# A change to a kernel

A Trainium2 kernel in raw Bass. Each change is traced through the code before it is run; then its result is given, and at the end why.

## The inputs

From the reference program:

~~~python
kernel_name = 'mk_flamingo_gated_d1_seqx_r4_ce8df3'
~~~

The reference program's inputs, by name, type and shape:

~~~text
x: float32 [4, 512, 512]
ctx_1024: float32 [4, 512, 256]
g_xattn: float32 [1]
g_ffn: float32 [1]
L0_xattn_in_proj_w: float32 [512, 256]
L0_xattn_conv_w: float32 [512, 4]
L0_xattn_conv_b: float32 [512]
L0_xattn_x_proj_w: float32 [48, 512]
L0_xattn_dt_proj_w: float32 [512, 16]
L0_xattn_dt_proj_b: float32 [512]
L0_xattn_A_log: float32 [512, 16]
L0_xattn_D: float32 [512]
L0_ffn_gate_w: float32 [16, 512]
L0_ffn_w13: float32 [16, 704, 512]
L0_ffn_w2: float32 [16, 512, 352]
L0_ffn_sw13: float32 [1408, 512]
L0_ffn_sw2: float32 [512, 704]
~~~

## The kernel

This version passes the check below. Parts that the changes do not touch are left out, as marked.

~~~python
from contextlib import ExitStack
import concourse.bass as bass
from concourse import mybir
F32 = mybir.dt.float32
F32R = mybir.dt.float32r
I32 = mybir.dt.int32
U32 = mybir.dt.uint32
ALU = mybir.AluOpType
ACT = mybir.ActivationFunctionType
AX = mybir.AxisListType
P = 128
NB, L, H = 4, 512, 512
DM, DI, DS, DR, DC = 256, 512, 16, 16, 4
J = DI // P
TC = L // P
KC = DM // P
E, TOPK, I = 16, 6, 352
NX = E + 2
# ... lines 19 to 23 left out
ROW = H + NX + 2
TOKENS = NB * L
TT = TOKENS // P
NS = 2 * TT
NR = TOPK * TT + E
NT = NS + NR
LISTS = TT * TOPK // 4
# ... lines 31 to 40 left out
ACT_WORK = {1: [("inproj", "pre", 0)], 2: [("inproj", "pre", 1)], 3: [("inproj", "pre", 2)], 4: [("inproj", "pre", 3)],
            6: [("rstd", "both", 0)], 7: [("silu", "pre", 0), ("siluz", "own", 0)],
# ... lines 43 to 45 left out
DVE_WORK = {0: [("y", "epi", 0)], 1: [("inproj", "pre", 0), ("yz", "epi", 0)], 2: [("inproj", "pre", 1), ("yt", "epi", 0)],
            3: [("inproj", "pre", 2), ("yt", "epi", 1)], 4: [("inproj", "pre", 3), ("yt", "epi", 2), ("yt", "epi", 3)],
            5: [("stats2", "epi", 0), ("stats", "own", 0)], 6: [("nmr", "own", 0), ("norm", "epi", 0)],
# ... lines 49 to 59 left out
def batch_steps(work, b):
    first, last = isinstance(b, int) and b < 1, isinstance(b, int) and b >= NB - 1
    scanned = not isinstance(b, int) or 0 <= b < NB
    out = []
    for n in range(DS):
        if scanned:
            out.append(("step", b, n))
        for kind, whose, i in work.get(n, ()):
# ... lines 68 to 71 left out
            elif scanned or (whose == "both" and not (isinstance(b, int) and b < 0)):
# ... lines 73 to 76 left out
def stage_a(eng, work, handlers, between=None, after_scans=None):
# ... lines 78 to 85 left out
    with eng.Fori(1, NB - 1) as b:
        run(b)
    run(NB - 1)
    if after_scans:
        after_scans()
    run(NB)
def mamba_moe(nc, x, ctxT, g_x, g_f, inT, convw, convb, xpT, dtwT, dtb, alog, dvec,
              gateT, wall, ident_d, iota_d, tri_d, ones_d, reset_d, steps_d, tile_d, ids_d, trash_d, out):
    rows_d = nc.dram_tensor("token_rows", (TOKENS + P, ROW), F32, kind="Internal").ap()
    acc_d = nc.dram_tensor("sums", (TOKENS + P, H), F32, kind="Internal").ap()
    list_d = nc.dram_tensor("token_lists", (P * NR, 1), I32, kind="Internal").ap()
    c_d = nc.dram_tensor("c_rows", (NB, DS, L), F32, kind="Internal").ap()
    x_rows = x.rearrange("b (c p) h -> b p c h", p=P)
    acc_v = acc_d[0:TOKENS, :].rearrange("(b c p) h -> b p c h", p=P, c=TC)
    rows_v = rows_d[0:TOKENS, :].rearrange("(b c p) h -> b p c h", p=P, c=TC)
    with ExitStack() as ctx:
        def alloc(stack, name, shape, dt=F32):
            return stack.enter_context(nc.sbuf_tensor(name, shape, dt))
        def sem(name):
            return ctx.enter_context(nc.semaphore(name))
        banks = [ctx.enter_context(nc.psum_tensor(f"bank{i}", [P, 512], F32)) for i in range(8)]
        ysum, dbu, misc = banks[0:4], banks[4:6], banks[6:8]
        ident = alloc(ctx, "ident", [P, P])
        zero = alloc(ctx, "zero", [P, ROW])
        sel = alloc(ctx, "sel", [P, E, TT])
        ids = alloc(ctx, "ids", [P, NT], I32)
        own = alloc(ctx, "own", [P, TT], I32)
        tri = alloc(ctx, "tri", [P, P])
        ones = alloc(ctx, "ones", [P, P])
        reset = alloc(ctx, "reset", [P, E, TT])
# ... lines 116 to 121 stand in the diff
        dA = alloc(mem, "dA", [P, 4, L])
        hs = alloc(mem, "hs", [P, 4, L])
        crow = alloc(mem, "crow", [P, 4, L])
        hc = alloc(mem, "hc", [P, 4, L])
        delta = alloc(mem, "delta", [P, 2, J, L])
        duT = alloc(mem, "duT", [P, 2, TC, DI])
        sw = alloc(mem, "sw", [P, J, L])
        st1 = alloc(mem, "st1", [P, L])
        st2 = alloc(mem, "st2", [P, L])
        ctxt = alloc(mem, "ctxt", [P, KC, L])
        xpad = alloc(mem, "xpad", [P, J, L + 4])
        xd = alloc(mem, "xd", [XP, L])
        iota16 = alloc(mem, "iota16", [P, DS])
        inw = alloc(mem, "inw", [P, KC, DI])
        xpw = alloc(mem, "xpw", [P, J, XP])
        dtw = alloc(mem, "dtw", [DR, DI])
        cw = alloc(mem, "cw", [P, J, DC])
        cb = alloc(mem, "cb", [P, J])
        dtbias = alloc(mem, "dtbias", [P, J])
        dsk = alloc(mem, "dsk", [P, J])
        aneg = alloc(mem, "aneg", [P, J, DS])
        aexp = alloc(mem, "aexp", [P, J, DS])
        gx = alloc(mem, "gx", [P, 1])
        gf = alloc(mem, "gf", [P, 1])
        tgx = alloc(mem, "tgx", [P, 1])
# ... lines 147 to 151 left out
        u = alloc(mem, "u", [P, 2, J, L])
        sz = alloc(mem, "sz", [P, J, L])
# ... lines 154 to 158 left out
        nmr = alloc(mem, "nmr", [P, TC])
        du = alloc(mem, "du", [P, J, L])
        y = du
        btn = alloc(mem, "btn", [P, TC, DS])
        btc = alloc(mem, "btc", [P, TC, DS])
        bst2 = alloc(mem, "bst2", [P, TC, 6])
        bag2 = alloc(mem, "bag2", [P, TC, 2])
        rstd2 = alloc(mem, "rstd2", [P, TC])
        rowb = alloc(mem, "rowb", [P, TC, ROW])
        xlT = alloc(mem, "xlT", [P, TC, HK, P])
        mx = alloc(mem, "mx", [P, TC])
        lgs = alloc(mem, "lgs", [P, TC, E])
        ex = alloc(mem, "ex", [P, TC, E])
        sm = alloc(mem, "sm", [P, TC])
        rsm = alloc(mem, "rsm", [P, TC])
        sc = alloc(mem, "sc", [P, TC, E])
        m8 = alloc(mem, "m8", [P, TC, 8])
        ix = alloc(mem, "ix", [P, TC, 8], U32)
        ixf = alloc(mem, "ixf", [P, TC, 8])
        eq = alloc(mem, "eq", [P, TC, E, TOPK])
        mask = alloc(mem, "mask", [P, TC, E])
        s6 = alloc(mem, "s6", [P, TC])
        r6 = alloc(mem, "r6", [P, TC])
        r6g = alloc(mem, "r6g", [P, TC])
        mem.close()
# ... lines 184 to 190 stand in the diff
        sg = alloc(ctx, "sg", [P, 2, I])
        am = alloc(ctx, "am", [P, 2, IP])
        ah = alloc(ctx, "ah", [P, 2, IP], F32R)
        al = alloc(ctx, "al", [P, 2, IP], F32R)
        ys = alloc(ctx, "ys", [P, 4, H])
        meta = alloc(ctx, "meta", [P, 3, NT], I32)
        gid = alloc(ctx, "gid", [P, 4], I32)
        aid = alloc(ctx, "aid", [P, 4], I32)
        total = alloc(ctx, "total", [P, E, TT])
        before = alloc(ctx, "before", [P, E, TT])
        upto = alloc(ctx, "upto", [P, E, TT])
        over = alloc(ctx, "over", [P, E, TT])
        tiles_e = alloc(ctx, "tiles_e", [P, E])
        one_e = alloc(ctx, "one_e", [P, E])
        end_e = alloc(ctx, "end_e", [P, E])
        first_e = alloc(ctx, "first_e", [P, E])
        rank = alloc(ctx, "rank", [P, E, TT])
        ranki = alloc(ctx, "ranki", [P, E, TT], I32)
        lowi = alloc(ctx, "lowi", [P, E, TT], I32)
        highi = alloc(ctx, "highi", [P, E, TT], I32)
        place = alloc(ctx, "place", [P, E, TT])
        eqb = alloc(ctx, "eqb", [P, TT, TOPK, E])
        posf = alloc(ctx, "posf", [P, TT, TOPK])
        posi = alloc(ctx, "posi", [P, TT * TOPK], I32)
        cur = alloc(ctx, "cur", [P, 4], I32)
# ... lines 216 to 261 left out
        rows_stored = sem("rows_stored")
# ... lines 263 to 267 left out
        gathered = sem("gathered")
        zero_done = sem("zero_done")
        blank_in = sem("blank_in")
        plan_in = sem("plan_in")
# ... lines 272 to 274 left out
        meta_ready = sem("meta_ready")
        counts_read = sem("counts_read")
        pos_ready = sem("pos_ready")
# ... lines 278 to 296 left out
        pad_done = sem("pad_done")
        GATE_STEPS = 15
        N_CONST = 13
        N_PLAN = 8
        PLAN_STEPS = 22
        def at_least(eng, s, v):
            if isinstance(v, int) and v <= 0:
                return
            eng.wait_ge(s, v)
        waited = {e: sem(f"waited_{e}") for e in ("sp", "act", "dve", "pe", "pool")}
        def apart(eng, s, v, who):
            at_least(eng, s, v)
            if not isinstance(v, int):
                eng.sem_inc(waited[who], 1)
        def tile_groups(eng):
            return eng.value_load(fours[0:1, 0:1], min_val=(NS + E) // 4, max_val=NT // 4)
        def tiles_but_12(eng):
            return eng.value_load(fours[0:1, 1:2], min_val=NS + E - 12, max_val=NT - 12)
        block = ctx.enter_context(nc.Block())
        @block.sync
        def _(sp):
            consts = [(ident, ident_d), (iota16, iota_d), (inw, inT.rearrange("(k p) e -> p k e", p=P)),
                      (xpw, xpT.rearrange("(k p) m -> p k m", p=P)), (dtw, dtwT),
                      (cw, convw.rearrange("(j p) c -> p j c", p=P)), (cb, convb.rearrange("(j p) -> p j", p=P)),
                      (dtbias, dtb.rearrange("(j p) -> p j", p=P)), (dsk, dvec.rearrange("(j p) -> p j", p=P)),
                      (aexp, alog.rearrange("(j p) n -> p j n", p=P)), (gw, gateT.rearrange("(k p) e -> p k e", p=P)),
                      (gx, g_x.partition_broadcast(P)), (gf, g_f.partition_broadcast(P))]
            with nc.allow_non_contiguous_dma(reason="per-channel vectors of 512 values"):
                for dst, src in consts:
                    sp.dma_start(dst[:], src).then_inc(const_in, 16)
                sp.wait_ge(zero_done, 1)
# ... lines 328 to 336 stand in the diff
                    apart(sp, full[bank], m + 1, "sp")
                sp.dma_start(ctxt[:], ctxT[bass.ds(q, 1)].rearrange("a (k p) t -> p (a k) t", p=P)).then_inc(ctx_in, 16)
            def xrow_(q, _):
                if not (isinstance(q, int) and q < 2):
                    apart(sp, base_stored, 16 * q, "sp")
                    apart(sp, norm_done, TC * (q - 1), "sp")
                sp.dma_start(xrow[:, bass.ds(q % 2, 1)].rearrange("p a c h -> p (a c) h"),
                             x_rows[bass.ds(q, 1)].rearrange("a p c h -> p (a c) h")).then_inc(xrow_in, 16)
            def xproj(q, _):
                bank, m = use("xproj", 0, q)
                apart(sp, gone[bank], m + 1, "sp")
                sp.dma_start(c_d[bass.ds(q, 1)].rearrange("a n t -> (a n) t"), xd[CP:CP + DS, :]).then_inc(cd_stored, 16)
            def c_row(b, n):
                if n == 0:
                    apart(sp, cd_stored, 16 * (b + 1), "sp")
                apart(sp, hc_done, (b * DS + n - 3) * J, "sp")
                src = c_d[bass.ds(b, 1), n, :].rearrange("a t -> (a t)")
                sp.dma_start(crow[:, n % 4, :], src.partition_broadcast(P)).then_inc(crow_in[n % 4], 16)
            def step(b, n):
                if n + 3 < DS:
                    c_row(b, n + 3)
                elif not (isinstance(b, int) and b == NB - 1):
                    c_row(b + 1, n + 3 - DS)
            def norm(b, _):
                apart(sp, x2_done, TC * (b + 1), "sp")
                sp.dma_start(acc_v[bass.ds(b, 1)].rearrange("a p c h -> p (a c) h"), xrow[:, bass.ds(b % 2, 1)].rearrange("p a c h -> p (a c) h")).then_inc(base_stored, 16)
            def gate(b, _):
                apart(sp, gate_step, GATE_STEPS * (b + 1), "sp")
                apart(sp, norm_done, TC * (b + 1), "sp")
                sp.dma_start(rows_v[bass.ds(b, 1)].rearrange("a p c h -> p (a c) h"), rowb[:]).then_inc(rows_stored, 16)
# ... lines 367 to 372 stand in the diff
            def first_weights():
                sp.wait_ge(summed, NB * DS * J)
                fetch(0)
            stage_a(sp, SP_WORK, {"load": load, "xrow": xrow_, "xproj": xproj, "step": step, "norm": norm, "gate": gate},
                    first_rows, first_weights)
            sp.wait_ge(rows_stored, 16 * (NB + 1))
            sp.wait_ge(base_stored, 16 * (NB + 1))
            sp.wait_ge(norm_done, TC * NB)
            fetch(1)
            fetch(2)
            sp.wait_ge(listed, 16 * TOPK * TT)
            sp.dma_start(ids[:, NS:NT], list_d.rearrange("(p t) a -> p (t a)", p=P)).then_inc(ids_in, 16)
            with sp.Fori(3, NX) as e:
                fetch(e)
            apart(sp, added, 16 * (tiles_but_12(sp) + 12), "sp")
            sp.dma_start(out.rearrange("b s h -> (b s) h"), acc_d[0:TOKENS, :]).then_inc(copied, 16)
            sp.wait_ge(copied, 16)
        @block.scalar
        def _(act):
            act.wait_ge(const_in, 16 * N_CONST)
            nc.scalar.activation(aneg[:], aexp[:], ACT.Exp).then_inc(setup_act, 1)
            nc.scalar.activation(tgx[:], gx[:], ACT.Tanh).then_inc(setup_act, 1)
            nc.scalar.activation(tgf[:], gf[:], ACT.Tanh).then_inc(setup_act, 1)
            act.wait_ge(setup_dve, 1)
            def evacuate(stage, i, q, dst, cols, parts=P):
                bank, m = use(stage, i, q)
                apart(act, full[bank], m + 1, "act")
                nc.scalar.copy(dst, misc[bank][0:parts, 0:cols]).then_inc(gone[bank], 1)
            def rstd_(b, _):
                own = not (isinstance(b, int) and b == NB)
                before = not (isinstance(b, int) and b == 0)
                if own:
                    apart(act, stats_done, b + 1, "act")
                    nc.scalar.activation(lnv[:], bag[:, :, 1], ACT.Ln, bias=eps[:]).then_inc(lnv_done, 1)
                if before:
                    apart(act, bag2_done, b, "act")
                    nc.scalar.activation(lnv2[:], bag2[:, :, 1], ACT.Ln, bias=eps[:]).then_inc(lnv2_done, 1)
                if own:
                    apart(act, lnv_done, b + 1, "act")
                    nc.scalar.activation(rstd[:], lnv[:], ACT.Exp, scale=-0.5).then_inc(rstd_done, 1)
                if before:
                    apart(act, lnv2_done, b, "act")
                    nc.scalar.activation(rstd2[:], lnv2[:], ACT.Exp, scale=-0.5).then_inc(rstd2_done, 1)
            def inproj(q, j):
                at_least(act, conv_done, DC * (J * (q - 1) + j + 1) if not (isinstance(q, int) and q == 0) else 0)
                evacuate("inproj", j, q, xpad[:, j, 3:3 + L], L)
            def silu(q, _):
                for j in range(J):
                    apart(act, conv_done, DC * (J * q + j + 1), "act")
                    uj = u[:, bass.ds(q % 2, 1), j, :].rearrange("p a t -> p (a t)")
                    nc.scalar.activation(uj, uj, ACT.Silu, bias=cb[:, j:j + 1]).then_inc(silu_done, 1)
            def siluz(b, _):
                apart(act, nmr_done, b + 1, "act")
                apart(act, yz_done, J * b, "act")
                for j in range(J):
                    nc.scalar.activation(sz[:, j, :], xrow[:, bass.ds(b % 2, 1), j, :].rearrange("p a t -> p (a t)"),
                                         ACT.Silu, bias=nmr[:, j:j + 1], scale=rstd[:, j:j + 1]).then_inc(siluz_done, 1)
            def xproj(q, _):
                at_least(act, cd_stored, 16 * q)
                if not (isinstance(q, int) and q == 0):
                    bank, m = use("bt", 0, q - 1)
                    act.wait_ge(full[bank], m + 1)
                evacuate("xproj", 0, q, xd[:], L, XP)
# ... lines 436 to 445 left out
            def dut(q, j):
                bank, m = use("dut", j, q)
                apart(act, full[bank], m + 1, "act")
                nc.scalar.copy(duT[:, bass.ds(q % 2, 1), :, j * P:(j + 1) * P].rearrange("p a c t -> p (a c) t"),
                               misc[bank][:].rearrange("p (c t) -> p c t", t=P)).then_inc(gone[bank], 1)
            def step(b, n):
# ... lines 452 to 461 left out
                for t in range(TC):
                    g = nc.scalar.activation(gt[:, n % 2, t, :], duT[:, bass.ds(b % 2, 1), t, :].rearrange("p a t -> p (a t)"),
                                             ACT.Copy, scale=btc[:, t, n:n + 1])
                g.then_inc(g_done, 1)
                for j in range(J):
                    apart(act, scanned, (b * DS + n - 1) * J + j + 1, "act")
                    nc.scalar.activation(dA[:, j, :], delta[:, bass.ds(b % 2, 1), j, :].rearrange("p a t -> p (a t)"),
# ... lines 469 to 475 left out
            def split_high(e, t):
                half = bass.ds((e % 2) * WCOLS, WCOLS)
# ... lines 478 to 480 left out
            def first_weights():
                act.wait_ge(summed, NB * DS * J)
# ... lines 483 to 499 left out
            def y_out(t, s, slot):
                apart(act, down_done, t + 1, "act")
                apart(act, added, 16 * (t - 3), "act")
                nc.scalar.copy(ys[:, bass.ds(slot, 1), :].rearrange("p a h -> p (a h)"), banks[6 + s][:]).then_inc(ys_done, 1)
            def next_weights(t):
                e = act.value_load(meta[0:1, 2, bass.ds(t, 1)], min_val=0, max_val=NX - 1)
                with act.If(e > 0):
                    split_high(e, t)
            act.wait_ge(rows_stored, 16 * (NB + 1))
            act.wait_ge(base_stored, 16 * (NB + 1))
# ... lines 510 to 518 left out
            act.wait_ge(meta_ready, 1)
            groups = tile_groups(act)
            with act.Fori(2, 2 * groups - 1) as i:
                for k in (1, 2):
                    t, s = 2 * i + k, k % 2
                    a_high(t - 1, 1 - s)
                    x_high(t + 1, 1 - s)
                    gate_up(t, s)
                    y_out(t - 1, 1 - s, (t - 1) % 4)
                    next_weights(t)
            last = tiles_but_12(act) + 11
            a_high(last - 1, 0)
            gate_up(last, 1)
            y_out(last - 1, 0, 2)
            next_weights(last)
            a_high(last, 1)
            y_out(last, 1, 3)
        @block.gpsimd
        def _(pool):
            def step(b, n):
                pool.wait_ge(crow_in[n % 4], 16 * (b * (DS // 4) + n // 4 + 1))
                for j in range(J):
                    i = (b * DS + n) * J + j
                    pool.wait_ge(scanned, i + 1)
                    at_least(pool, summed, i - 3)
                    nc.gpsimd.tensor_tensor(hc[:, j, :], hs[:, j, :], crow[:, n % 4, :], ALU.mult).then_inc(hc_done, 1)
            stage_a(pool, {}, {"step": step})
            def split_low(e):
                half = bass.ds((e % 2) * WCOLS, WCOLS)
                apart(pool, wh_done, e + 1, "pool")
                nc.gpsimd.tensor_tensor(wl[:, half], wraw[:], wh[:, half], ALU.subtract).then_inc(wl_done, 1)
            def gather(t, s):
                apart(pool, xt_turned, t - 3, "pool")
                apart(pool, cc_done, t - 3, "pool")
                apart(pool, gathered, 16 * t, "pool")
                nc.gpsimd.tensor_copy(gid[:, s:s + 1], ids[:, bass.ds(t, 1)]).then_inc(gid_done, 1)
                apart(pool, gid_done, t + 1, "pool")
                pool.indirect_dma_start(xt[:, s, :], None, rows_d[:, :], bass.IndirectOffsetOnAxis(ap=gid[:, s:s + 1], axis=0)).then_inc(gathered, 16)
            def add(t, s):
                apart(pool, ys_done, t + 1, "pool")
                apart(pool, added, 16 * t, "pool")
                nc.gpsimd.tensor_copy(aid[:, s:s + 1], ids[:, bass.ds(t, 1)]).then_inc(aid_done, 1)
                apart(pool, aid_done, t + 1, "pool")
                pool.indirect_dma_start(acc_d[:, :], bass.IndirectOffsetOnAxis(ap=aid[:, s:s + 1], axis=0), ys[:, s, :], None,
                                        compute_op=ALU.add).then_inc(added, 16)
            def list_tokens(i, k):
                apart(pool, listed, 16 * 4 * i, "pool")
                nc.gpsimd.tensor_copy(cur[:], posi[:, bass.ds(i * 4, 4)]).then_inc(cur_done, 1)
                apart(pool, cur_done, i + 1, "pool")
                for c in range(4):
                    pool.indirect_dma_start(list_d[:, :], bass.IndirectOffsetOnAxis(ap=cur[:, c:c + 1], axis=0),
                                            own[:, 4 * k + c:4 * k + c + 1], None).then_inc(listed, 16)
            def next_weights(t):
                e = pool.value_load(meta[0:1, 2, bass.ds(t, 1)], min_val=0, max_val=NX - 1)
# ... lines 573 to 594 stand in the diff
                    next_weights(4 * i + k)
                    add(4 * i + k, k)
                    list_tokens(4 * i + k, k)
            for t in range(LISTS, LISTS + 4):
                if t + AHEAD == NS:
                    pool.wait_ge(ids_in, 16)
                gather(t + AHEAD, (t + AHEAD) % 4)
                next_weights(t)
                add(t, t % 4)
            groups = tile_groups(pool)
            with pool.Fori(LISTS // 4 + 1, groups - 2) as i:
                for k in range(4):
                    gather(4 * i + k + AHEAD, (k + AHEAD) % 4)
                    next_weights(4 * i + k)
                    add(4 * i + k, k)
            rest = tiles_but_12(pool) + 4
            for k in range(8):
                if k + AHEAD < 8:
                    gather(rest + k + AHEAD, (k + AHEAD) % 4)
                next_weights(rest + k)
                add(rest + k, k % 4)
        @block.vector
        def _(dve):
            nc.vector.memset(eps[:], LN_EPS)
            nc.vector.memset(one[:], 1.0)
            nc.vector.memset(xpad[:], 0.0).then_inc(setup_dve, 1)
            dve.wait_ge(setup_act, 3)
            nc.vector.tensor_scalar(aneg[:], aneg[:], -1.0, None, ALU.mult).then_inc(setup_dve, 1)
# ... lines 623 to 625 left out
            nc.vector.tensor_scalar(rowb[:, :, H:H + 2], rowb[:, :, H:H + 2], tgf[:, 0:1], None,
                                    ALU.mult).then_inc(setup_dve, 1)
            def stats(q, _):
                apart(dve, xrow_in, 16 * (q + 1), "dve")
                if not (isinstance(q, int) and q == 0):
                    apart(dve, siluz_done, J * q, "dve")
                for c in range(TC):
                    nc.vector.bn_stats(bst[:, c, :], xrow[:, bass.ds(q % 2, 1), c, :].rearrange("p a h -> p (a h)")).then_inc(bst_done, 1)
# ... lines 634 to 637 left out
            def nmr_(q, _):
                dve.wait_ge(rstd_done, q + 1)
                nc.vector.scalar_tensor_tensor(out=nmr[:], in0=bag[:, :, 0], scalar=-1.0, in1=rstd[:],
                                               op0=ALU.mult, op1=ALU.mult).then_inc(nmr_done, 1)
            def inproj(q, j):
# ... lines 643 to 646 left out
                uj = u[:, bass.ds(q % 2, 1), j, :].rearrange("p a t -> p (a t)")
                nc.vector.tensor_scalar(uj, xpad[:, j, 3:3 + L], cw[:, j, 3:4], None, ALU.mult).then_inc(conv_done, 1)
                for k in (2, 1, 0):
                    dve.wait_ge(conv_done, DC * (J * q + j) + 3 - k)
                    nc.vector.scalar_tensor_tensor(out=uj, in0=xpad[:, j, k:k + L], scalar=cw[:, j, k:k + 1], in1=uj,
                                                   op0=ALU.mult, op1=ALU.add).then_inc(conv_done, 1)
            def row(a, q, j):
                return a[:, bass.ds(q % 2, 1), j, :].rearrange("p a t -> p (a t)")
            def dt(q, j):
                bank, m = use("dt", j, q)
                if j == 0:
                    if not (isinstance(q, int) and q < 2):
# ... lines 659 to 662 left out
                nc.vector.tensor_scalar(row(delta, q, j), misc[bank][:], dtbias[:, j:j + 1], None, ALU.add).then_inc(gone[bank], 1)
                dve.wait_ge(gone[bank], m + 1)
                nc.vector.scalar_tensor_tensor(out=du[:, j, :], in0=row(delta, q, j), scalar=-1.0, in1=row(delta, q, j),
                                               op0=ALU.mult, op1=ALU.min).then_inc(nv_done, 1)
            def delta_(q, j):
                i = J * q + j
                dve.wait_ge(sw_done, i + 1)
                nc.vector.tensor_scalar(st1[:], du[:, j, :], 1.0, -1.0, ALU.add, ALU.add).then_inc(st_done, 1)
                dve.wait_ge(st_done, 3 * i + 1)
                nc.vector.tensor_tensor(st2[:], du[:, j, :], st1[:], ALU.subtract).then_inc(st_done, 1)
                dve.wait_ge(st_done, 3 * i + 2)
                nc.vector.tensor_tensor(st1[:], sw[:, j, :], st2[:], ALU.add).then_inc(st_done, 1)
                dve.wait_ge(st_done, 3 * i + 3)
                nc.vector.scalar_tensor_tensor(out=row(delta, q, j), in0=row(delta, q, j), scalar=0.0, in1=st1[:],
                                               op0=ALU.max, op1=ALU.add).then_inc(delta_done, 1)
                apart(dve, delta_done, i + 1, "dve")
                apart(dve, silu_done, J * q + j + 1, "dve")
                nc.vector.tensor_tensor(du[:, j, :], row(delta, q, j), row(u, q, j), ALU.mult).then_inc(du_done, 1)
            def step(b, n):
                for j in range(J):
# ... lines 683 to 686 left out
                    nc.vector.tensor_tensor_scan(hs[:, j, :], dA[:, j, :], dbu[j % 2][:], 0.0,
                                                 ALU.mult, ALU.add).then_inc(scanned, 1)
            def y_(b, _):
                if isinstance(b, int) and b == NB - 1:
# ... lines 691 to 694 left out
                for j in range(J):
                    dve.wait_ge(summed, ((b + 1) * DS - 1) * J + j + 1)
                    nc.vector.scalar_tensor_tensor(out=y[:, j, :], in0=row(u, b, j), scalar=dsk[:, j:j + 1], in1=ysum[j][:],
                                                   op0=ALU.mult, op1=ALU.add).then_inc(y_done, 1)
            def yz(b, _):
                for j in range(J):
                    apart(dve, y_done, J * b + j + 1, "dve")
                    dve.wait_ge(siluz_done, J * b + j + 1)
                    nc.vector.tensor_tensor(y[:, j, :], y[:, j, :], sz[:, j, :], ALU.mult).then_inc(yz_done, 1)
            def yt(b, t):
# ... lines 705 to 707 left out
                nc.vector.scalar_tensor_tensor(out=x2, in0=misc[bank][:], scalar=tgx[:, 0:1],
                                               in1=x2,
                                               op0=ALU.mult, op1=ALU.add).then_inc(gone[bank], 1)
# ... lines 711 to 717 left out
            def norm(b, _):
                apart(dve, rstd2_done, b + 1, "dve")
                apart(dve, rows_stored, 16 * (b + 1), "dve")
                for t in range(TC):
                    nc.vector.tensor_scalar(rowb[:, t, 0:H], row(xrow, b, t), bag2[:, t, 0:1], rstd2[:, t:t + 1],
                                            ALU.subtract, ALU.mult).then_inc(norm_done, 1)
            def gate(b, part):
                done = [part]
                steps = GATE_STEPS * b
                def chained(ins):
                    ins.then_inc(gate_step, 1)
                    done[0] += 1
                    apart(dve, gate_step, steps + done[0], "dve")
                if part == 0:
# ... lines 732 to 734 left out
                    chained(nc.vector.tensor_reduce(mx[:], logits, AX.X, ALU.max))
                    nc.vector.tensor_tensor(lgs[:], logits, mx[:].unsqueeze(2).to_broadcast([P, TC, E]),
                                            ALU.subtract).then_inc(gone[bank], 1)
                    return
                dve.wait_ge(exp_done, b + 1)
                chained(nc.vector.tensor_reduce(sm[:], ex[:], AX.X, ALU.add))
                chained(nc.vector.reciprocal(rsm[:], sm[:]))
                chained(nc.vector.tensor_tensor(sc[:], ex[:], rsm[:].unsqueeze(2).to_broadcast([P, TC, E]), ALU.mult))
                for t in range(TC):
                    ins = nc.vector.max(m8[:, t, :], sc[:, t, :])
                chained(ins)
                for t in range(TC):
                    ins = nc.vector.max_index(ix[:, t, :], m8[:, t, :], sc[:, t, :])
                chained(ins)
                chained(nc.vector.tensor_copy(ixf[:], ix[:]))
                chained(nc.vector.tensor_tensor(
                    eq[:], iota16[:].unsqueeze(1).unsqueeze(3).to_broadcast([P, TC, E, TOPK]),
                    ixf[:, :, 0:TOPK].unsqueeze(2).to_broadcast([P, TC, E, TOPK]), ALU.is_equal))
                chained(nc.vector.tensor_reduce(mask[:], eq[:], AX.X, ALU.add))
                nc.vector.tensor_copy(sel[:, :, bass.ds(b * TC, TC)].rearrange("p e c -> p c e"), mask[:]).then_inc(sel_done, 1)
                nc.vector.tensor_copy(choice[:, bass.ds(b * TC, TC), :], ixf[:, :, 0:TOPK]).then_inc(sel_done, 1)
                chained(nc.vector.tensor_tensor(sc[:], mask[:], sc[:], ALU.mult))
                chained(nc.vector.tensor_reduce(s6[:], m8[:, :, 0:TOPK], AX.X, ALU.add))
                chained(nc.vector.tensor_scalar(s6[:], s6[:], 1e-20, None, ALU.add))
                chained(nc.vector.reciprocal(r6[:], s6[:]))
                chained(nc.vector.tensor_scalar(r6g[:], r6[:], tgf[:, 0:1], None, ALU.mult))
                chained(nc.vector.tensor_tensor(rowb[:, :, H + 2:H + NX], sc[:], r6g[:].unsqueeze(2).to_broadcast([P, TC, E]), ALU.mult))
# ... lines 762 to 764 left out
            dve.wait_ge(rows_stored, 16 * (NB + 1))
            dve.wait_ge(base_stored, 16 * (NB + 1))
            nc.vector.memset(am[:], 0.0).then_inc(pad_done, 1)
            nc.vector.memset(one_e[:], 1.0).then_inc(pad_done, 1)
            dve.wait_ge(pad_done, 2)
            done = [0]
            def chained(ins):
                ins.then_inc(plan_step, 1)
                done[0] += 1
                dve.wait_ge(plan_step, done[0])
            def all_of(a):
                return a.rearrange("p e c -> p (e c)")
            def read_counts():
                dve.wait_ge(plan_in, 16 * N_PLAN)
                dve.wait_ge(counted, 1)
                nc.vector.tensor_copy(all_of(before[:]), banks[1][:, 0:E * TT]).then_inc(counts_read, 1)
                nc.vector.tensor_copy(all_of(total[:]), banks[0][:, 0:E * TT]).then_inc(counts_read, 1)
                dve.wait_ge(counts_read, 2)
                chained(nc.vector.tensor_tensor_scan(all_of(upto[:]), all_of(reset[:]), all_of(total[:]), 0.0, ALU.mult, ALU.add))
            def count_tiles():
                chained(nc.vector.tensor_tensor(over[:], upto[:, :, TT - 1:TT].to_broadcast([P, E, TT]),
                                                steps[:].unsqueeze(1).to_broadcast([P, E, TT]), ALU.is_gt))
                chained(nc.vector.tensor_reduce(tiles_e[:], over[:], AX.X, ALU.add))
                chained(nc.vector.tensor_scalar(tiles_e[:], tiles_e[:], 1.0, None, ALU.max))
                chained(nc.vector.tensor_tensor_scan(end_e[:], one_e[:], tiles_e[:], float(NS), ALU.mult, ALU.add))
                nc.vector.tensor_scalar(lasti[:], end_e[:, E - 1:E], 3.0, None, ALU.add).then_inc(pad_done, 1)
# ... lines 791 to 796 stand in the diff
                chained(nc.vector.tensor_reduce(slot[:], past[:], AX.X, ALU.add))
                chained(nc.vector.tensor_tensor(slot[:], slot[:], tileno[:, 1, :], ALU.add))
                chained(nc.vector.tensor_scalar(meta[:, 0, :], slot[:], 1.0, None, ALU.add))
                chained(nc.vector.tensor_copy(sloti[:], slot[:]))
                chained(nc.vector.tensor_scalar(odd[:], sloti[:], 1, None, ALU.bitwise_and))
# ... lines 802 to 833 stand in the diff
                nc.vector.tensor_tensor(xl[:, s, :], banks[0][:], xh[:, s, :], ALU.subtract).then_inc(xl_done, 1)
            def take_weight(t, s4):
                if isinstance(t, int) and t < 3:
                    e = 1
                else:
                    e = dve.value_load(meta[0:1, 0, bass.ds(t, 1)], min_val=1, max_val=NX)
                apart(dve, gathered, 16 * (t + 1), "dve")
                at_least(dve, am_done, t - 1)
                nc.vector.tensor_copy(cc[:, s4 % 2:s4 % 2 + 1], xt[:, s4, H:H + 1] if isinstance(e, int) else xt[:, s4, bass.ds(H - 1 + e, 1)]).then_inc(cc_done, 1)
            def multiply(t, s):
                dve.wait_ge(sg_done, t + 1)
                dve.wait_ge(cc_done, t + 1)
                at_least(dve, am_turned, t - 1)
                nc.vector.scalar_tensor_tensor(out=am[:, s, 0:I], in0=sg[:, s, :], scalar=cc[:, s:s + 1],
                                               in1=banks[2 + 2 * s][:, 0:I], op0=ALU.mult, op1=ALU.mult).then_inc(am_done, 1)
            def a_low(t, s):
                dve.wait_ge(ah_done, t + 1)
                at_least(dve, down_done, t - 1)
                nc.vector.tensor_tensor(al[:, s, :], banks[5][:, 0:IP], ah[:, s, :], ALU.subtract).then_inc(al_done, 1)
            def tile(t, s4):
                s = s4 % 2
                a_low(t - 1, 1 - s)
                take_weight(t + 1, (s4 + 1) % 4)
                x_low(t + 1, 1 - s)
                multiply(t, s)
            read_counts()
            take_weight(0, 0)
            x_low(0, 0)
            take_weight(1, 1)
            x_low(1, 1)
# ... lines 864 to 873 stand in the diff
                    tile(4 * i + 3 + k, (3 + k) % 4)
            last = tiles_but_12(dve) + 11
            a_low(last - 1, 0)
            multiply(last, 1)
            a_low(last, 1)
        @block.tensor
        def _(pe):
            pe.wait_ge(const_in, 16 * N_CONST)
            def claim(stage, i, q, held=False):
                bank, m = use(stage, i, q)
                if held:
                    apart(pe, gone[bank], m, "pe")
                else:
                    at_least(pe, gone[bank], m)
                return misc[bank], full[bank]
            def inproj(q, j):
                pe.wait_ge(ctx_in, 16 * (q + 1))
                bank, done = claim("inproj", j, q)
                for k in range(KC):
                    mm = nc.tensor.matmul(bank[:], inw[:, k, j * P:(j + 1) * P], ctxt[:, k, :], start=k == 0, stop=k == KC - 1)
                mm.then_inc(done, 1)
            def xproj(q, _):
                pe.wait_ge(silu_done, J * (q + 1))
                bank, done = claim("xproj", 0, q)
                for k in range(J):
                    mm = nc.tensor.matmul(bank[0:XP, :], xpw[:, k, :], u[:, bass.ds(q % 2, 1), k, :].rearrange("p a t -> p (a t)"),
# ... lines 900 to 907 left out
            def bt(q, _):
                bank, done = claim("bt", 0, q, True)
                if not (isinstance(q, int) and q == 0):
# ... lines 911 to 926 left out
            def step(b, n):
                before = (b, n - 1) if n else None if isinstance(b, int) and b == 0 else (b - 1, DS - 1)
                pe.wait_ge(g_done, b * DS + n + 1)
                for j in range(J):
# ... lines 931 to 934 left out
                    if before and j in (1, 2):
                        add_product(*before, j - 1)
            def rest(b, n):
                before = (b, n - 1) if n else None if isinstance(b, int) and b == 0 else (b - 1, DS - 1)
                if before:
                    add_product(*before, 2)
                    add_product(*before, 3)
# ... lines 942 to 971 left out
            stage_a(pe, PE_WORK, {"inproj": inproj, "xproj": xproj, "bt": bt, "dt": dt, "dut": dut, "step": step,
                                 "rest": rest, "yt": yt, "xlt": xlt, "gate": gate, "skip": skip},
                    after_scans=lambda: tail(NB - 1, 0))
            pe.wait_ge(rows_stored, 16 * (NB + 1))
            pe.wait_ge(sel_done, 2 * NB)
            pe.wait_ge(plan_in, 16 * N_PLAN)
            nc.tensor.matmul(banks[1][:, 0:E * TT], tri[:], sel[:].rearrange("p e c -> p (e c)"), start=True, stop=True)
            nc.tensor.matmul(banks[0][:, 0:E * TT], ones[:], sel[:].rearrange("p e c -> p (e c)"), start=True, stop=True).then_inc(counted, 1)
            pe.wait_ge(counts_read, 2)
            def turn_x(t, s):
                apart(pe, gathered, 16 * (t + 1), "pe")
                at_least(pe, xl_done, t)
                for k in range(HK):
                    mm = nc.tensor.transpose(banks[0][:, k * P:(k + 1) * P], xt[:, s, k * P:(k + 1) * P], ident[:])
# ... lines 986 to 1005 left out
            def columns(w, start, size):
                return w[:, start:start + size] if isinstance(start, int) else w[:, bass.ds(start, size)]
# ... lines 1008 to 1016 left out
            def weights_of(t):
                needed = pe.value_load(meta[0:1, 0, bass.ds(t, 1)], min_val=1, max_val=NX)
                apart(pe, wl_done, needed, "pe")
                return pe.value_load(meta[0:1, 1, bass.ds(t, 1)], min_val=0, max_val=WCOLS)
            def tile(t, s4, old, off, more=True):
                s = s4 % 2
                up(t, s, (0, 1), off)
                turn_a(t - 1, 1 - s)
                up(t, s, (2, 3), off)
                if more:
                    turn_x(t + 1, (s4 + 1) % 4)
                down(t - 1, 1 - s, old() if callable(old) else old)
# ... lines 1029 to 1034 left out
            pe.wait_ge(meta_ready, 1)
            groups = tile_groups(pe)
            with pe.Fori(0, groups - 1) as i:
                def old():
                    return pe.value_load(meta[0:1, 1, bass.ds(4 * i + 2, 1)], min_val=0, max_val=WCOLS)
# ... lines 1040 to 1044 left out
            def of_last(k):
                return pe.value_load(meta[0:1, 1, bass.ds(last - k, 1)], min_val=0, max_val=WCOLS)
# ... lines 1047 to 1049 left out
def kernel(**inputs):
# ... lines 1051 to 1069 left out
    reset = np.ones((P, E, TT), np.float32)
    reset[:, :, 0] = 0
    number = np.stack([tiles, np.minimum(tiles // TT, 2)]).astype(np.float32)
    arrays = {
# ... lines 1074 to 1077 left out
        "ident_d": np.eye(P, dtype=np.float32), "iota_d": np.tile(np.arange(DS, dtype=np.float32), (P, 1)),
        "tri_d": np.triu(np.ones((P, P), np.float32), 1), "ones_d": np.ones((P, P), np.float32), "reset_d": reset,
        "steps_d": np.tile(np.arange(TT, dtype=np.float32) * P, (P, 1)), "tile_d": np.tile(number, (P, 1, 1)),
        "ids_d": np.int32(P) * (np.arange(NS, dtype=np.int32) % TT) + part, "trash_d": TOKENS + part + np.zeros((P, NR), np.int32),
# ... lines 1082 to 1085 left out
    out = nc.dram_tensor("out_x", (NB, L, H), F32, kind="ExternalOutput").ap()
# ... lines 1087 to 1089 left out
~~~

## The check

Each version is built for the chip and then run in the instruction-level simulator with its race detector on. The run must end, and the outputs must be finite and agree with the reference within bounds. A version can fail by a data race, a semaphore race, a deadlock, NaN or inf, wrong values, a read of memory that it has not written, or a refusal by the build. The simulator fills memory that was never written with NaN and refuses most reads of bytes that still belong to an earlier tile.

## Change 1, to the kernel above

~~~diff
--- before.py
+++ after.py
@@ -116,6 +116,7 @@
         steps = alloc(ctx, "steps", [P, TT])
         tileno = alloc(ctx, "tileno", [P, 2, NT])
         iotab = alloc(ctx, "iotab", [P, E])
+        xt = alloc(ctx, "xt", [P, 4, ROW])
         choice = alloc(ctx, "choice", [P, TT, TOPK])
         mem = ExitStack()
         gt = alloc(mem, "gt", [P, 2, TC, DI])
@@ -184,7 +185,6 @@
         wraw = alloc(ctx, "wraw", [P, WCOLS])
         wh = alloc(ctx, "wh", [P, 2 * WCOLS], F32R)
         wl = alloc(ctx, "wl", [P, 2 * WCOLS], F32R)
-        xt = alloc(ctx, "xt", [P, 4, ROW])
         xh = alloc(ctx, "xh", [P, 2, H], F32R)
         xl = alloc(ctx, "xl", [P, 2, H], F32R)
         cc = alloc(ctx, "cc", [P, 2])
@@ -328,9 +328,6 @@
                 sp.dma_start(rows_d[TOKENS:TOKENS + P, :], zero[:]).then_inc(rows_stored, 16)
                 sp.dma_start(acc_d[TOKENS:TOKENS + P, :], zero[:, 0:H]).then_inc(base_stored, 16)
                 sp.dma_start(list_d.rearrange("(p t) a -> p (t a)", p=P), trash_d).then_inc(blank_in, 16)
-            for dst, src in ((ids[:, 0:NS], ids_d), (own[:], ids_d[:, 0:TT]), (tri[:], tri_d), (ones[:], ones_d),
-                             (reset[:], reset_d), (steps[:], steps_d), (tileno[:], tile_d), (iotab[:], iota_d)):
-                sp.dma_start(dst, src).then_inc(plan_in, 16)
             def load(q, _):
                 if not (isinstance(q, int) and q == 0):
                     bank, m = use("inproj", 3, q - 1)
@@ -367,6 +364,9 @@
             def first_rows():
                 for n in range(3):
                     c_row(0, n)
+                for dst, src in ((ids[:, 0:NS], ids_d), (own[:], ids_d[:, 0:TT]), (tri[:], tri_d), (ones[:], ones_d),
+                                 (reset[:], reset_d), (steps[:], steps_d), (tileno[:], tile_d), (iotab[:], iota_d)):
+                    sp.dma_start(dst, src).then_inc(plan_in, 16)
             def fetch(e):
                 at_least(sp, wl_done, e)
                 sp.dma_start(wraw[:], wall[bass.ds(e, 1)].rearrange("a p c -> p (a c)")).then_inc(raw_in, 16)
@@ -573,22 +573,23 @@
                 with pool.If(e > 0):
                     split_low(e)
             pool.wait_ge(summed, NB * DS * J)
+            pool.wait_ge(plan_in, 16 * N_PLAN)
+            pool.wait_ge(rows_stored, 16 * NB)
+            for t in range(4):
+                gather(t, t)
             split_low(0)
             pool.wait_ge(rows_stored, 16 * (NB + 1))
             pool.wait_ge(base_stored, 16 * (NB + 1))
             pool.wait_ge(blank_in, 16)
-            pool.wait_ge(plan_in, 16 * N_PLAN)
-            for t in range(4):
-                gather(t, t)
             gather(4, 0)
             split_low(1)
             for t in range(4):
                 gather(t + AHEAD, (t + AHEAD) % 4)
                 add(t, t)
                 if t == 0:
-                    pool.wait_ge(meta_ready, 1)
                     pool.wait_ge(pos_ready, 1)
                 list_tokens(t, t)
+            pool.wait_ge(meta_ready, 1)
             with pool.Fori(1, LISTS // 4) as i:
                 for k in range(4):
                     gather(4 * i + k + AHEAD, (k + AHEAD) % 4)
@@ -791,6 +792,26 @@
                 dve.wait_ge(pad_done, 3)
                 chained(nc.vector.tensor_scalar(fours[:, 0:1], lasti[:], 2, None, ALU.arith_shift_right))
                 chained(nc.vector.tensor_scalar(fours[:, 1:2], fours[:, 0:1], 4.0, -12.0, ALU.mult, ALU.add))
+            def place_tokens():
+                chained(nc.vector.tensor_tensor(rank[:], upto[:], total[:], ALU.subtract))
+                chained(nc.vector.tensor_tensor(ranki[:], rank[:], before[:], ALU.add))
+                nc.vector.tensor_scalar(highi[:], ranki[:], 7, None, ALU.arith_shift_right).then_inc(pad_done, 1)
+                chained(nc.vector.tensor_scalar(lowi[:], ranki[:], P - 1, None, ALU.bitwise_and))
+                dve.wait_ge(pad_done, 4)
+                chained(nc.vector.scalar_tensor_tensor(out=place[:], in0=lowi[:], scalar=float(NR), in1=highi[:],
+                                                       op0=ALU.mult, op1=ALU.add))
+                chained(nc.vector.scalar_tensor_tensor(out=first_e[:], in0=end_e[:], scalar=float(NS), in1=tiles_e[:],
+                                                       op0=ALU.subtract, op1=ALU.subtract))
+                chained(nc.vector.tensor_tensor(place[:], place[:], first_e[:].unsqueeze(2).to_broadcast([P, E, TT]), ALU.add))
+                nc.vector.tensor_tensor(eqb[:], choice[:].unsqueeze(3).to_broadcast([P, TT, TOPK, E]),
+                                        iotab[:].unsqueeze(1).unsqueeze(1).to_broadcast([P, TT, TOPK, E]), ALU.is_equal).then_inc(pad_done, 1)
+                dve.wait_ge(pad_done, 5)
+                nc.vector.tensor_tensor(eqb[:], eqb[:], place[:].rearrange("p e c -> p c e").unsqueeze(2).to_broadcast([P, TT, TOPK, E]),
+                                        ALU.mult).then_inc(pad_done, 1)
+                dve.wait_ge(pad_done, 6)
+                nc.vector.tensor_reduce(posf[:], eqb[:], AX.X, ALU.add).then_inc(pad_done, 1)
+                dve.wait_ge(pad_done, 7)
+                nc.vector.tensor_copy(posi[:].rearrange("p (k c) -> p c k", c=TT), posf[:]).then_inc(pos_ready, 1)
             def fill_table():
                 chained(nc.vector.tensor_tensor(past[:], tileno[:, 0, :].unsqueeze(2).to_broadcast([P, NT, E - 1]),
                                                 end_e[:, 0:E - 1].unsqueeze(1).to_broadcast([P, NT, E - 1]), ALU.is_ge))
@@ -802,32 +823,12 @@
                 chained(nc.vector.tensor_scalar(meta[:, 1, :], odd[:], float(WCOLS), None, ALU.mult))
                 chained(nc.vector.tensor_tensor(fresh[:, 1:NT], slot[:, 1:NT], slot[:, 0:NT - 1], ALU.subtract))
                 nc.vector.memset(fresh[:, 0:1], 0.0).then_inc(pad_done, 1)
-                dve.wait_ge(pad_done, 4)
+                dve.wait_ge(pad_done, 8)
                 chained(nc.vector.scalar_tensor_tensor(out=fresh[:], in0=slot[:], scalar=float(NX - 1), in1=fresh[:],
                                                        op0=ALU.is_lt, op1=ALU.mult))
                 nc.vector.scalar_tensor_tensor(out=meta[:, 2, :], in0=slot[:], scalar=1.0, in1=fresh[:],
                                                op0=ALU.add, op1=ALU.mult).then_inc(meta_ready, 1)
-            def place_tokens():
-                chained(nc.vector.tensor_tensor(rank[:], upto[:], total[:], ALU.subtract))
-                chained(nc.vector.tensor_tensor(ranki[:], rank[:], before[:], ALU.add))
-                nc.vector.tensor_scalar(highi[:], ranki[:], 7, None, ALU.arith_shift_right).then_inc(pad_done, 1)
-                chained(nc.vector.tensor_scalar(lowi[:], ranki[:], P - 1, None, ALU.bitwise_and))
-                dve.wait_ge(pad_done, 5)
-                chained(nc.vector.scalar_tensor_tensor(out=place[:], in0=lowi[:], scalar=float(NR), in1=highi[:],
-                                                       op0=ALU.mult, op1=ALU.add))
-                chained(nc.vector.scalar_tensor_tensor(out=first_e[:], in0=end_e[:], scalar=float(NS), in1=tiles_e[:],
-                                                       op0=ALU.subtract, op1=ALU.subtract))
-                chained(nc.vector.tensor_tensor(place[:], place[:], first_e[:].unsqueeze(2).to_broadcast([P, E, TT]), ALU.add))
                 assert done[0] == PLAN_STEPS
-                nc.vector.tensor_tensor(eqb[:], choice[:].unsqueeze(3).to_broadcast([P, TT, TOPK, E]),
-                                        iotab[:].unsqueeze(1).unsqueeze(1).to_broadcast([P, TT, TOPK, E]), ALU.is_equal).then_inc(pad_done, 1)
-                dve.wait_ge(pad_done, 6)
-                nc.vector.tensor_tensor(eqb[:], eqb[:], place[:].rearrange("p e c -> p c e").unsqueeze(2).to_broadcast([P, TT, TOPK, E]),
-                                        ALU.mult).then_inc(pad_done, 1)
-                dve.wait_ge(pad_done, 7)
-                nc.vector.tensor_reduce(posf[:], eqb[:], AX.X, ALU.add).then_inc(pad_done, 1)
-                dve.wait_ge(pad_done, 8)
-                nc.vector.tensor_copy(posi[:].rearrange("p (k c) -> p c k", c=TT), posf[:]).then_inc(pos_ready, 1)
             def x_low(t, s):
                 dve.wait_ge(xh_done, t + 1)
                 at_least(dve, up_done, t - 1)
@@ -864,10 +865,10 @@
             count_tiles()
             multiply(0, 0)
             tile(1, 1)
+            place_tokens()
+            tile(2, 2)
             fill_table()
             dve.wait_ge(meta_ready, 1)
-            tile(2, 2)
-            place_tokens()
             groups = tile_groups(dve)
             with dve.Fori(0, groups - 1) as i:
                 for k in range(4):
~~~

### Trace

1. The hunks in order.
 - `xt` moves from after `mem.close()` to before `mem`.
 - The eight `plan_in` DMAs move into `first_rows`.
 - Pool runs `gather(0..3)` after `rows_stored >= 16*NB` and `plan_in`, ahead of `split_low(0)` and of the `rows_stored`/`base_stored` waits for `NB + 1`. Its `meta_ready` wait moves after the four list tiles.
 - `place_tokens` goes before `tile(2, 2)` and `fill_table` after it. `pad_done` targets become 4 to 7 and 8.

2. Space. ROW = 512+18+2 = 532, so `xt` takes 8512 bytes. Permanent tiles with it come to about 16.5 KB. The printed stage tiles, with a 16384-byte `xrow` assumed for the omitted lines, come to about 187 KB. About 203 KB stands against about 208 KiB, so no overflow shows.

3. `plan_in`. The destinations are all permanent tiles. Pool and PE wait for 16*8 = 128, and DVE waits in `read_counts`. This closes.

4. `pad_done`. There are 2 at the start, 3 from `lasti`, 4 from `highi`, 5 to 7 from `eqb`, `eqb`, `posf`, and 8 from the `fresh` memset. Each wait matches. The chained count is only reordered, so `PLAN_STEPS` still holds at its new place.

5. `rows_stored >= 64`. The increments are the zero rows plus b=0, 1, 2. Batch 3's store needs `norm_done` 16, and `norm(3)` itself waits for 64. No increment of batch 3 can fill the count. `ids` for t=0..3 name rows 0 to 511, which batch 0 stored.

6. Is every byte that the early gather writes free of stage A? `xt` is now permanent. But `gather` also runs `tensor_copy(gid[:, s:s + 1], ...)`, and `gid` is still allocated after `mem.close()`, over stage A bytes. The old waits for `rows_stored` 80 and `base_stored` 80 stood before this write; the new wait is for 64 only.

7. Where `gid` lies, counted from the base of `mem`. WCOLS is not printed; 4*704 + 3*512 = 4352 columns fits the shapes. `wraw`, `wh`, `wl` then end at 87,040. `xh` and `xl` reach 95,232, `cc`/`sg` about 98,056, `am`/`ah`/`al` about 107,272, `ys` about 115,464, `meta` about 117,192, and `gid` follows. Stage A's `aexp` ends near 116,720 (XP about 80), then come the small scalars and the omitted lines, which must hold `gw` and `xrow`. So `gid` falls in `gw` or near the start of `xrow` slot 0.

8. Does a wait order those bytes? In slot 0, a late reader is the `acc_v` store of b=2, which adds to `base_stored`. SP issues it before the b=2 rows store, but the Trainium skill's DMA page says completion is not FIFO per issuing engine, and only that DMA's own semaphore proves it. Pool has seen `summed`, `plan_in` and `rows_stored` 64; no printed chain waits for `base_stored` 64 before the copy. In `gw`, PE's router matmul of batch 3 is also not ordered, since `summed` 256 precedes it. Either placement leaves an access of stage A open against the write of `gid`.

9. DRAM. `indirect_dma_start(xt..., rows_d[:, :], ...)` reads while SP's `gate(3)` may write rows 1536 to 2047. The actual rows are disjoint; a checker that takes the whole source pattern would report this pair too. Whether it does is not shown.

10. DVE order. `tile(2, 2)` calls `take_weight(3, 3)`. There `t < 3` is false, so `dve.value_load(meta[0:1, 0, bass.ds(3, 1)], ...)` runs. `fill_table` writes `meta[:, 0, :]` only afterwards, on the same engine. The load takes stale bytes at about offset 116 KB, bounded by 1..NX. That is a second fault, certain on every schedule.

11. Could `tile(2, 2)` hang before the table? ACT's printed `meta_ready` wait follows its omitted opening tiles, and PE's follows lines 1029 to 1034. Those lines decide it; nothing printed makes a cycle. Pool's `add(0..3)` and `list_tokens` need `ys_done` and `pos_ready`, and `place_tokens` needs no table. This closes as far as printed.

12. Weighing. Two faults stand: the unwritten `meta` read, and the early `gid` write over live stage A bytes. The second depends on sizes in omitted lines, but both likely placements race, and it is met during batch 3's epilogue, well before DVE reaches tile 2. The forecast is a data race first, with the premature `meta` read as the close alternative.

Verdict before the run: it fails with a data race (chance of passing: 4 in 100).

### Result

The version read memory that it had not written, or went out of bounds.

~~~text
RuntimeError: Attempt to read data for sbuf tensor meta (id: 91) accessed memory that's potentially conflicting with
  - dtw (line 103, 
~~~

## Trying a fix

Step 10 found it: `take_weight(3, 3)` reads `meta` before `fill_table`; the cut message names `meta` (id 91) over `dtw` (line 103 is the message's). Tile 3 has slot 0, so constant 1 suffices. Step 6's `gid` shares the lifetime slip and becomes permanent.

~~~diff
--- before.py
+++ after.py
@@ -118,4 +118,5 @@
         iotab = alloc(ctx, "iotab", [P, E])
         xt = alloc(ctx, "xt", [P, 4, ROW])
+        gid = alloc(ctx, "gid", [P, 4], I32)
         choice = alloc(ctx, "choice", [P, TT, TOPK])
         mem = ExitStack()
@@ -195,5 +196,4 @@
         ys = alloc(ctx, "ys", [P, 4, H])
         meta = alloc(ctx, "meta", [P, 3, NT], I32)
-        gid = alloc(ctx, "gid", [P, 4], I32)
         aid = alloc(ctx, "aid", [P, 4], I32)
         total = alloc(ctx, "total", [P, E, TT])
@@ -835,5 +835,5 @@
                 nc.vector.tensor_tensor(xl[:, s, :], banks[0][:], xh[:, s, :], ALU.subtract).then_inc(xl_done, 1)
             def take_weight(t, s4):
-                if isinstance(t, int) and t < 3:
+                if isinstance(t, int) and t < 4:
                     e = 1
                 else:
~~~

Tile 3 now takes column `H` without a table read, and the loop's first dynamic `take_weight(4)` follows `meta_ready`. `gid` no longer overlays stage A and adds 16 bytes of data per partition beside `xt`. The remaining risks are the checker's view of `rows_d` during `gate(3)`, and the left-out opening tiles of PE and ACT. A pass is likelier than not. Chance of passing: 70 in 100.

The patched version passed the check.

The run confirms that the check accepts the constant for tile 3 together with a permanent `gid`; the `gid` move is not proven necessary, and the patched version was not run on a chip. It cures the fault and keeps the new order, for 16 more bytes of data per partition in stage A. By the code, putting `fill_table()` back ahead of `tile(2, 2)` would also remove the early `meta` read (not run), but it gives up part of the change. The two hunks do not mend one shared slip: `meta` was read before its own first write, which a permanent `meta` would not cure, while the concern over `gid` was a write to bytes that stage A might still use.

## Why change 1 failed

The deciding rule is the check's own: a version can fail by a read of memory that it has not written, and most reads of bytes that still belong to an earlier tile are refused, this `value_load` of `meta` among them. Before the change, `fill_table()` and `dve.wait_ge(meta_ready, 1)` stood ahead of `tile(2, 2)` and protected the load.

By the code a chip would be harmed too (not run): old bytes taken as an integer would choose the column copied into `cc` for tile 3.

The trace in hindsight. Step 10 found the real fault and called it certain on every schedule. Step 12 then ranked the possible `gid` race of steps 6 to 8 above it, though it granted that this race depends on sizes in omitted lines. Step 8 concluded that "Either placement leaves an access of stage A open", but the placement was assumed: WCOLS, XP and the tiles between `tgx` and `u` are not printed. The failing run named no race, and the patched version moved `gid`. Step 8 was also too strong in saying that only the `acc_v` store's own semaphore proves that store done with `xrow`. The store only reads `xrow`, and within one ring a later packet's write comes after an earlier packet's read. Where the b=2 rows store runs on the same rings, `rows_stored` 64 therefore orders that read before the copy into `gid`. This does not order the router matmul's read of `gw`.

Step 10 also said the stale bytes are "bounded by 1..NX". The call names that range, but no printed line clamps the loaded value to it.

Step 9 left open whether the checker takes the whole source pattern of `rows_d`. The patched version keeps `rows_d[:, :]` and the wait for `rows_stored` 64, and it passed, so this check reported no race on that pair.

To carry over. When a table's fill is moved after a pipelined tile step, trace the step's prefetch index (t + 1 here) against the static cutoff that skips the table load. A read that precedes its only write on one engine should rank above a race that depends on an assumed layout.
